# A change to a kernel

A Trainium2 kernel in Tile. Each change is traced through the code before it is run; then its result is given, and at the end why.

## The inputs

From the reference program:

~~~python
kernel_name = 'mk_prb_d1_jaxref_r2_d10c29'
_drawn_inputs = setup_inputs
def setup_inputs(seed: int=0):
    np.random.seed(seed)
    _w = jnp.asarray
    def _L0_attn_setup():
        import jax, jax.numpy as jnp
        import numpy as np
        B, S, D, H = (4, 1024, 512, 16)
        HD = D // H
        key = jax.random.key(seed)
        ks = jax.random.split(key, 5)
        s = 1.0 / np.sqrt(D)
        return {'x': jax.random.normal(ks[0], (B, S, D), dtype=jnp.float32), 'W_attn': jax.random.normal(ks[1], (D, 3 * D), dtype=jnp.float32) * s, 'b_attn': jnp.zeros((3 * D,), dtype=jnp.float32), 'W_proj': jax.random.normal(ks[2], (D, D), dtype=jnp.float32) * s, 'b_proj': jnp.zeros((D,), dtype=jnp.float32)}
    _L0_attn_in = _L0_attn_setup()
    def _L0_ffn_setup():
        import jax, jax.numpy as jnp
        import numpy as np
        BLOCK = 16
        _GRID = jnp.array([0.0, 0.5, 1.0, 1.5, 2.0, 3.0, 4.0, 6.0], dtype=jnp.float32)
        _MID = jnp.array([0.25, 0.75, 1.25, 1.75, 2.5, 3.5, 5.0], dtype=jnp.float32)
        def fp4_quant_dequant(x):
            shape = x.shape
            xb = x.reshape(shape[:-1] + (shape[-1] // BLOCK, BLOCK))
            scale = jnp.max(jnp.abs(xb), axis=-1, keepdims=True) / 6.0
            scale = jnp.maximum(scale, jnp.float32(1e-12))
            xn = xb / scale
            idx = jnp.searchsorted(_MID, jnp.abs(xn))
            q = _GRID[idx] * jnp.sign(xn) * scale
            return q.reshape(shape)
        def fp4_linear(x, w):
            xq = fp4_quant_dequant(x)
            wq = fp4_quant_dequant(w)
            return jnp.einsum('bsk,nk->bsn', xq, wq)
        key = jax.random.key(seed)
        k1, k2, k3, k4 = jax.random.split(key, 4)
        H, I = (512, 1408)
        x = jax.random.normal(k1, (4, 2048, H), dtype=jnp.float32)
        w_gate = jax.random.normal(k2, (I, H), dtype=jnp.float32) * 0.02
        w_up = jax.random.normal(k3, (I, H), dtype=jnp.float32) * 0.02
        w_down = jax.random.normal(k4, (H, I), dtype=jnp.float32) * 0.02
        return {'x': x, 'w_gate': w_gate, 'w_up': w_up, 'w_down': w_down}
    _L0_ffn_in = _L0_ffn_setup()
    _d = {'L0_attn_x': _L0_attn_in['x'], 'L0_attn_W_attn': _L0_attn_in['W_attn'], 'L0_attn_b_attn': _L0_attn_in['b_attn'], 'L0_attn_W_proj': _L0_attn_in['W_proj'], 'L0_attn_b_proj': _L0_attn_in['b_proj'], 'L0_ffn_w_gate': _L0_ffn_in['w_gate'], 'L0_ffn_w_up': _L0_ffn_in['w_up'], 'L0_ffn_w_down': _L0_ffn_in['w_down']}
    _x0 = _d['L0_attn_x']
    _d['L0_attn_x'] = jax.random.normal(jax.random.fold_in(jax.random.key(seed), 1), (8, 1024, 512), dtype=_x0.dtype)
    del _x0
    return _d
def setup_inputs(seed=0):
    import zlib
    import numpy as np
    out = dict(_drawn_inputs(seed))
    spreads = {'L0_attn_b_attn': (0.0, 0.1), 'L0_attn_b_proj': (0.0, 0.1)}
    factors = {}
    for name, (base, spread) in spreads.items():
        noise = np.random.default_rng([zlib.crc32(name.encode()), seed]).standard_normal(out[name].shape)
        drawn = base * np.exp(spread * noise) if base else spread * noise
        out[name] = jnp.asarray(drawn.astype(out[name].dtype))
    for name, factor in factors.items():
        out[name] = (out[name] * factor).astype(out[name].dtype)
    return out
~~~

## The kernel

This version passes the check below.

~~~python
import itertools
from contextlib import ExitStack
import concourse.bass as bass
import concourse.tile as tile
from concourse import mybir
from concourse.masks import make_causal_mask, make_identity
from concourse._compat import with_exitstack
F32 = mybir.dt.float32
F32R = mybir.dt.float32r
BF16 = mybir.dt.bfloat16
I32 = mybir.dt.int32
AF = mybir.ActivationFunctionType
ALU = mybir.AluOpType
AX = mybir.AxisListType
PSUM = bass.MemoryType.PSUM
DRAM = bass.MemoryType.DRAM
P = 128
HEADS = 16
BLOCK = 16
EPS = 1e-5
MASKED = -1e30
@with_exitstack
def kernel_body(
    ctx: ExitStack,
    tc: tile.TileContext,
    x: bass.AP,
    w_attn: bass.AP,
    b_attn: bass.AP,
    w_proj: bass.AP,
    b_proj: bass.AP,
    w_gate: bass.AP,
    w_up: bass.AP,
    w_down: bass.AP,
    out: bass.AP,
):
    nc = tc.nc
    B, S, D = x.shape
    I = w_gate.shape[0]
    HD = D // HEADS
    NC = D // P
    NI = I // P
    NT = S // P
    QT = 2
    QW = QT * P
    HPC = P // HD
    HU = 2
    NU = HEADS // HU
    assert NU == NT
    QG = 4
    W = QG * P
    VW = HD + 1
    AHEAD = 10
    LAG = 8
    SCALE = HD**-0.5
    CW = 4 * P
    chunks = [(c, min(CW, I - c)) for c in range(0, I, CW)]
    const = ctx.enter_context(tc.tile_pool(name="const", bufs=1))
    p1 = ctx.enter_context(tc.tile_pool(name="p1", bufs=1))
    p2 = ctx.enter_context(tc.tile_pool(name="p2", bufs=2))
    p3 = ctx.enter_context(tc.tile_pool(name="p3", bufs=3))
    p4 = ctx.enter_context(tc.tile_pool(name="p4", bufs=4))
    p5 = ctx.enter_context(tc.tile_pool(name="p5", bufs=5))
    p8 = ctx.enter_context(tc.tile_pool(name="p8", bufs=8))
    dram = ctx.enter_context(tc.tile_pool(name="dram", bufs=4, space=DRAM))
    ps_g = ctx.enter_context(tc.tile_pool(name="ps_g", bufs=6, space=PSUM))
    ps_a = ctx.enter_context(tc.tile_pool(name="ps_a", bufs=1, space=PSUM))
    ident = const.tile([P, P], F32, name="ident")
    make_identity(nc, ident)
    mask = const.tile([P, P], F32, name="mask")
    make_causal_mask(nc, mask, mask_val=MASKED)
    power = const.tile([P, 1], F32, name="power")
    nc.gpsimd.memset(power, -0.5)
    pick_f = p1.tile([P, HPC, P], F32, name="full")
    pick = const.tile([P, HPC, P], F32R, name="pick")
    nc.gpsimd.memset(pick_f, 0.0)
    for k in range(HPC):
        nc.gpsimd.memset(pick_f[k * HD : (k + 1) * HD, k, :], 1.0)
    nc.vector.tensor_copy(pick, pick_f)
    shifts = []
    for k in range(2):
        sh = const.tile([P, QG, P], F32, name=f"shift{k}")
        nc.gpsimd.memset(sh, 0.0)
        shifts.append(sh)
    v_out = const.tile([P, QT, HEADS // 2, VW], F32, name="v")
    nc.gpsimd.memset(v_out, 1.0)
    bqk = const.tile([P, 2, NC], F32, name="bqk")
    bv = const.tile([P, NC], F32, name="bv")
    bp = const.tile([P, D], F32, name="bp")
    wgT = const.tile([P, NC, I], F32, name="wgT")
    wuT = const.tile([P, NC, I], F32, name="wuT")
    wdT = const.tile([P, NI, D], F32, name="wdT")
    wa_in = w_attn.rearrange("(c p) f -> p c f", p=P)
    wp_in = w_proj.rearrange("(c p) f -> p c f", p=P)
    clock = [0.0]
    waiting_list = []
    class Later:
        def __init__(self, us, action):
            self.due, self.action = clock[0] + us, action
            waiting_list.append(self)
        def now(self):
            if self.action is not None:
                action, self.action = self.action, None
                action()
    def passed(us):
        clock[0] += us
        for entry in [e for e in waiting_list if e.due <= clock[0]]:
            waiting_list.remove(entry)
            entry.now()
    class Ring:
        def __init__(self, pool, name, src, count=None):
            self.pool, self.name, self.src, self.count = pool, name, src, count
            self.cols = itertools.cycle(range(0, src.shape[2], 2 * P))
            self.loaded = []
        def load(self):
            if self.count is not None:
                self.count -= 1
                if self.count < 0:
                    return
            col = next(self.cols)
            w = self.pool.tile([P, NC, 2 * P], F32, name=self.name)
            nc.sync.dma_start(out=w, in_=self.src[:, :, col : col + 2 * P])
            self.loaded.append(w)
        def take(self):
            return self.loaded.pop(0)
    ring_a = Ring(p2, "wa", wa_in, B * NT // QT * 3 * D // (2 * P))
    ring_p = Ring(p1, "wp", wp_in)
    def load_biases():
        nc.sync.dma_start(out=bv, in_=b_attn[2 * D : 3 * D].rearrange("(c p) -> p c", p=P))
        nc.sync.dma_start(out=bp, in_=b_proj.partition_broadcast(P))
        wide = p1.tile([P, NC, P], F32, name="xqT")
        nc.vector.tensor_copy(wide, bv.unsqueeze(2).broadcast_to([P, NC, P]))
        for half in range(2):
            wp = ring_p.take()
            pb = ps_g.tile([P, 2 * P], F32, name="g")
            for c in range(NC):
                nc.tensor.matmul(pb, lhsT=wide[:, c, :], rhs=wp[:, c, :], start=(c == 0), stop=(c == NC - 1))
            cols = slice(half * 2 * P, (half + 1) * 2 * P)
            nc.vector.tensor_tensor(bp[:, cols], pb, bp[:, cols], ALU.add)
            ring_p.load()
    def quantised(src, w, xs, spreader=None):
        nb = w // BLOCK
        blocks = lambda a: a.rearrange("p (n e) -> p n e", e=BLOCK)
        spread = lambda a: a.unsqueeze(2).broadcast_to([P, nb, BLOCK])
        scale = p4.tile([P, CW // BLOCK], F32, name="scale")[:, :nb]
        inv = p4.tile([P, CW // BLOCK], F32, name="inv")[:, :nb]
        nc.vector.tensor_reduce(scale, blocks(src), AX.X, ALU.max, apply_absolute_value=True)
        nc.vector.tensor_scalar(scale, scale, 1.0 / 6.0, 1e-12, ALU.mult, ALU.max)
        nc.vector.reciprocal(inv, scale)
        nc.vector.tensor_scalar_mul(inv, inv, 1.0 - 2.0**-24)
        step = p2.tile([P, CW], F32, name="step")[:, :w]
        spreader = spreader or nc.vector
        spreader.tensor_tensor(blocks(xs), blocks(src), spread(inv), ALU.mult)
        nc.vector.tensor_scalar(
            step.bitcast(I32), xs.bitcast(I32), 0x7F800000, None, ALU.bitwise_and
        )
        nc.vector.tensor_scalar(step, step, 1.0, 1.5 * 2.0**22, ALU.max, ALU.mult)
        nc.vector.tensor_tensor(xs, xs, step, ALU.add)
        nc.vector.tensor_tensor(xs, xs, step, ALU.subtract)
        spreader.tensor_tensor(blocks(xs), blocks(xs), spread(scale), ALU.mult)
        return xs
    def transposed(dst, src, n, engine):
        pt = ps_g.tile([P, 512], F32, name="g")
        for i in range(n):
            nc.tensor.transpose(pt[:, i * P : (i + 1) * P], src[:, i * P : (i + 1) * P], ident)
        engine(dst, pt[:, : n * P].rearrange("p (n e) -> p n e", e=P))
    def weights_quantised():
        pieces = []
        for src, dst in ((w_gate, wgT), (w_up, wuT), (w_down, wdT)):
            rows, cols = src.shape
            for r in range(0, rows, P):
                for c in range(0, cols, CW):
                    pieces.append((src, dst, r, c, min(CW, cols - c)))
        def load(src, dst, r, c, w):
            raw = p3.tile([P, CW], F32, name="hid")[:, :w]
            nc.sync.dma_start(out=raw, in_=src[r : r + P, c : c + w])
            return raw
        loaded = [load(*piece) for piece in pieces[:2]]
        done = []
        for k, piece in enumerate(pieces):
            if k + 2 < len(pieces):
                loaded.append(load(*pieces[k + 2]))
            raw = loaded.pop(0)
            done.append((piece, quantised(raw, piece[4], raw, nc.gpsimd)))
            yield 0.0
            if k > 0 or k == len(pieces) - 1:
                for (_, dst, r, c, w), wq in done[: 2 if k == len(pieces) - 1 else 1]:
                    transposed(dst[:, c // P : (c + w) // P, r : r + P], wq, w // P, nc.scalar.copy)
                done.pop(0)
            yield 0.5
    def load_tokens(tl):
        tl.xt = p2.tile([P, D], F32, name="xt")
        nc.sync.dma_start(out=tl.xt, in_=x[tl.b, tl.t * P : (tl.t + 1) * P, :])
    def normed(tl):
        xt = tl.xt
        stats = p4.tile([P, 6], F32, name="stats")
        mv = p4.tile([P, 2], F32, name="mv")
        rstd = p4.tile([P, 1], F32, name="rstd")
        nc.vector.bn_stats(stats, xt)
        nc.vector.bn_aggr(mv, stats)
        nc.vector.tensor_scalar_add(rstd, mv[:, 1:2], EPS)
        nc.gpsimd.tensor_tensor(rstd, rstd, power, ALU.pow)
        nc.vector.tensor_scalar(xt, xt, mv[:, 0:1], rstd, ALU.subtract, ALU.mult)
        if tl.n >= NT:
            tl.xs = quantised(xt, D, p1.tile([P, CW], F32, name="xs"))
    def prepare(tl):
        i = tl.t % QT
        if i == 0:
            tl.batch.xnT = p1.tile([P, NC, QW], F32, name="xnT")
        transposed(tl.batch.xnT[:, :, i * P : (i + 1) * P], tl.xt, NC, nc.scalar.copy)
        yield 0.5
        if tl.n >= NT:
            yield from keep_quantised(tl, tl.xs)
        if tl.n + 2 < N:
            load_tokens(tiles[tl.n + 2])
        if tl.n + 1 < N:
            normed(tiles[tl.n + 1])
        if i == QT - 1:
            yield from project(tl.batch, tl.t // QT)
    def prepare_late(tl):
        xt = p3.tile([P, D], F32, name="res")
        nc.sync.dma_start(out=xt, in_=x[tl.b, tl.t * P : (tl.t + 1) * P, :])
        tl.xt = xt
        yield 0.5
        normed(tl)
        xq = quantised(tl.xt, D, tl.xt)
        yield 2.0
        yield from keep_quantised(tl, xq)
    kept = []
    stored = []
    def settle(entries):
        while entries:
            entries.pop().now()
    def keep_quantised(tl, xq):
        settle(kept)
        xqT = p1.tile([P, NC, P], F32, name="xqT")
        transposed(xqT, xq, NC, nc.scalar.copy)
        tl.xq = dram.tile([P, NC, P], F32, name="xq_kept", bufs=AHEAD + LAG + 4)
        kept.append(Later(2.0, lambda: nc.sync.dma_start(out=tl.xq, in_=xqT)))
        yield 0.5
    def project(batch, g):
        xnT = batch.xnT
        for s in range(2):
            for f in range(0, NC, 2):
                wa = ring_a.take()
                pq = ps_g.tile([P, 2, QW], F32, name="g")
                for j in range(2):
                    for c in range(NC):
                        nc.tensor.matmul(
                            pq[:, j, :],
                            lhsT=wa[:, c, j * P : (j + 1) * P],
                            rhs=xnT[:, c, :],
                            start=(c == 0),
                            stop=(c == NC - 1),
                        )
                ring_a.load()
                settle(stored)
                full = p1.tile([P, 2, QW], F32, name="full")
                for j in range(2):
                    nc.scalar.activation(
                        full[:, j, :],
                        pq[:, j, :],
                        AF.Identity,
                        bias=bqk[:, s, f + j : f + j + 1],
                        scale=SCALE if s == 0 else 1.0,
                    )
                high = p1.tile([P, 2, QW], F32R, name="high")
                low = p1.tile([P, 2, QW], F32R, name="low")
                nc.vector.tensor_copy(high, full)
                nc.vector.tensor_tensor(low, full, high.bitcast(F32), ALU.subtract)
                def store(s=s, f=f, high=high, low=low):
                    for piece, part in ((0, high), (1, low)):
                        nc.sync.dma_start(
                            out=batch.qk[s, piece, f : f + 2, :, g * QW : (g + 1) * QW].rearrange("f p t -> p f t"),
                            in_=part.bitcast(F32),
                        )
                stored.append(Later(4.0, store))
                yield 3.4
        for f in range(0, NC, 2):
            wa = ring_a.take()
            pv = ps_g.tile([P, QT, 2 * P], F32, name="g")
            for i in range(QT):
                for c in range(NC):
                    nc.tensor.matmul(
                        pv[:, i, :],
                        lhsT=xnT[:, c, i * P : (i + 1) * P],
                        rhs=wa[:, c, :],
                        start=(c == 0),
                        stop=(c == NC - 1),
                    )
            ring_a.load()
            settle(stored)
            nc.scalar.copy(v_out[:, :, :, :HD], pv.rearrange("p i (h d) -> p i h d", d=HD))
            def store(h0=f * HPC):
                nc.sync.dma_start(
                    out=batch.v[g * QT : (g + 1) * QT, :, h0 : h0 + HEADS // 2, :].rearrange("t p h e -> p t h e"),
                    in_=v_out,
                )
            stored.append(Later(3.0, store))
            yield 3.4
    def load_half(un, h):
        f, r0 = un.u * HU // HPC, un.u * HU % HPC
        for name, s, pieces, lst in (("qs", 0, (0, 0, 1, 1), un.qs), ("ks", 1, (0, 1, 0, 1), un.ks)):
            tl = p5.tile([P, HU, W], F32R, name=name)
            for g, piece in enumerate(pieces):
                nc.sync.dma_start(
                    out=tl.bitcast(F32)[g * HD : (g + 1) * HD],
                    in_=un.batch.qk[s, piece, f, r0 * HD : (r0 + HU) * HD, h * W : (h + 1) * W].rearrange(
                        "(r d) t -> d r t", d=HD
                    ),
                )
            lst.append(tl)
    def load_values(un):
        for h in range(2):
            v = p4.tile([P, QG, HU, VW], F32, name="vs")
            nc.sync.dma_start(
                out=v,
                in_=un.batch.v[h * QG : (h + 1) * QG, :, un.u * HU : (un.u + 1) * HU, :].rearrange("t p h e -> p t h e"),
            )
            un.vs.append(v)
    def maxima(un):
        NK = NT * HU
        neg = p2.tile([P, NK], F32, name="neg")
        more = p2.tile([P, NK // 2], F32, name="more")
        for t in range(NT):
            Q, i = t // QG, t % QG
            for r in range(HU):
                k = t * HU + r
                for h in range(Q + 1):
                    n = W if h < Q else (i + 1) * P
                    sc = ps_g.tile([P, W], F32, name="g")
                    nc.tensor.matmul(
                        sc[:, :n],
                        lhsT=un.qs[Q][:, r, i * P : (i + 1) * P],
                        rhs=un.ks[h][:, r, :n],
                        start=True,
                        stop=True,
                    )
                    if h == Q:
                        nc.vector.tensor_tensor(sc[:, n - P : n], sc[:, n - P : n], mask, ALU.add)
                    dst = neg[:, k : k + 1] if h == 0 else more[:, k - NK // 2 : k - NK // 2 + 1]
                    nc.vector.tensor_reduce(dst, sc[:, :n], AX.X, ALU.max, negate=True)
                    yield n * 0.00044
        nc.vector.tensor_tensor(neg[:, NK // 2 :], neg[:, NK // 2 :], more, ALU.min)
        high = p2.tile([P, NK], F32R, name="neg_high")
        nc.vector.tensor_copy(high, neg)
        sh = shifts[un.n % 2]
        parts = sh.rearrange("p i (q r e) -> p q i r e", q=2, e=HD)
        as_parts = lambda a: a.rearrange("p (q i r) -> p q i r", q=2, r=HU)
        for q in range(2):
            nc.vector.tensor_copy(parts[:, q, :, :, 0], as_parts(high.bitcast(F32))[:, q])
            nc.vector.tensor_tensor(
                parts[:, q, :, :, 1], as_parts(neg)[:, q], as_parts(high.bitcast(F32))[:, q], ALU.subtract
            )
        yield 0.6
        pt = ps_g.tile([P, W], F32, name="g")
        for i in range(QG):
            nc.tensor.transpose(pt[:, i * P : (i + 1) * P], sh[:, i, :], ident)
        un.shT = p2.tile([P, W], F32R, name="shT")
        nc.scalar.copy(un.shT, pt)
        yield 0.5
    def weigh(un):
        f, r0 = un.u * HU // HPC, un.u * HU % HPC
        for Q in range(2):
            y = ps_a.tile([P, W], F32, name="y")
            last = (Q + 1) * QG - 1
            waiting = []
            def weighted():
                spent = 0.35
                for j, r, pr, q0 in waiting:
                    h, jj = j // QG, j % QG
                    nc.tensor.matmul(
                        y[r * 2 * HD : r * 2 * HD + VW, q0:],
                        lhsT=un.vs[h][:, jj, r, :],
                        rhs=pr[:, q0:],
                        start=(j == 0),
                        stop=(j == last),
                        skip_group_check=True,
                    )
                    spent += (W - q0) * 0.00088
                return spent
            for j in range(last + 1):
                h, jj = j // QG, j % QG
                q0 = jj * P if h == Q else 0
                fresh = []
                for r in range(HU):
                    w = ps_g.tile([P, W], F32, name="g")
                    nc.tensor.matmul(
                        w[:, q0:], lhsT=pick[:, Q * HU + r, :], rhs=un.shT[:, q0:], start=True, stop=False
                    )
                    nc.tensor.matmul(
                        w[:, q0:],
                        lhsT=un.ks[h][:, r, jj * P : (jj + 1) * P],
                        rhs=un.qs[Q][:, r, q0:],
                        start=False,
                        stop=True,
                    )
                    pr = p8.tile([P, W], F32, name="pr")
                    nc.scalar.activation(pr[:, q0:], w[:, q0:], AF.Exp)
                    if h == Q:
                        nc.gpsimd.affine_select(
                            out=pr[:, q0 : q0 + P],
                            in_=pr[:, q0 : q0 + P],
                            compare_op=ALU.is_ge,
                            fill=0.0,
                            base=0,
                            pattern=[[1, P]],
                            channel_multiplier=-1,
                        )
                    fresh.append((j, r, pr, q0))
                yield (W - q0) * 0.00044 * 4
                if j % 2 == 1 and waiting:
                    yield weighted()
                    waiting = []
                waiting += fresh
            yield weighted()
            yu = p2.tile([P, W], F32, name="yu")
            for r in range(HU):
                nc.scalar.copy(yu[r * 2 * HD : r * 2 * HD + VW, :], y[r * 2 * HD : r * 2 * HD + VW, :])
            def store(Q=Q, yu=yu):
                for r in range(HU):
                    rows = (r0 + r) * HD
                    nc.sync.dma_start(
                        out=un.batch.y[f, rows : rows + HD, Q * W : (Q + 1) * W],
                        in_=yu[r * 2 * HD : r * 2 * HD + HD, :],
                    )
                    nc.sync.dma_start(
                        out=un.batch.sums[un.u, r : r + 1, Q * W : (Q + 1) * W],
                        in_=yu[r * 2 * HD + HD : r * 2 * HD + VW, :],
                    )
                if Q == 1:
                    Later(8.0, invert)
            Later(4.0, store)
            yield 0.0
        def invert():
            flat = HU * S // P
            over = lambda a: a.rearrange("r (p e) -> (r p) e", e=flat)
            z = p2.tile([P, flat], F32, name="z")
            nc.sync.dma_start(out=z, in_=over(un.batch.sums[un.u]))
            nc.vector.reciprocal(z, z)
            Later(12.0, lambda: nc.sync.dma_start(out=over(un.batch.inverses[un.u]), in_=z))
    def load(tl):
        tl.xqT = p3.tile([P, NC, P], F32, name="xqT_in")
        nc.sync.dma_start(out=tl.xqT, in_=tl.xq)
    def network(tiles):
        def turn(job):
            job.hqT = p2.tile([P, CW // P, P], F32, name="hqT")
            transposed(job.hqT[:, : job.w // P, :], job.hq, job.w // P, nc.scalar.copy)
            yield 0.5
        def down(job):
            tl = job.tl
            if job.i0 == 0:
                tl.acc = ps_a.tile([P, D], F32, name="acc")
                tl.xr = p3.tile([P, D], F32, name="res")
                nc.sync.dma_start(out=tl.xr, in_=x[tl.b, tl.t * P : (tl.t + 1) * P, :])
                nc.gpsimd.tensor_tensor(tl.xr, tl.xr, bp, ALU.add)
            for j in range(job.w // P):
                i = job.i0 // P + j
                nc.tensor.matmul(
                    tl.acc, lhsT=job.hqT[:, j, :], rhs=wdT[:, i, :], start=(i == 0), stop=(i == NI - 1)
                )
                if j % 2 == 1 or j == job.w // P - 1:
                    yield 0.86 * (j % 2 + 1)
            if i == NI - 1:
                xr = tl.xr
                nc.vector.tensor_tensor(xr, tl.acc, xr, ALU.add)
                tl.part = dram.tile([P, D], F32, name="part_kept", bufs=NT + 8)
                tl.stored = Later(8.0, lambda: nc.sync.dma_start(out=tl.part, in_=xr))
            yield 0.1
        def product(job, wT):
            job.g = ps_g.tile([P, CW], F32, name="g")
            for c in range(NC):
                nc.tensor.matmul(
                    job.g[:, : job.w],
                    lhsT=job.tl.xqT[:, c, :],
                    rhs=wT[:, c, job.i0 : job.i0 + job.w],
                    start=(c == 0),
                    stop=(c == NC - 1),
                )
                if c % 2 == 1:
                    yield 1.7 * job.w / CW
        def gated(job):
            job.hid = p3.tile([P, CW], F32, name="hid")[:, : job.w]
            nc.scalar.activation(job.hid, job.g[:, : job.w], AF.Silu)
        def hidden(job):
            nc.vector.tensor_tensor(job.hid, job.hid, job.g[:, : job.w], ALU.mult)
            job.hq = quantised(job.hid, job.w, job.hid)
        def jobs():
            for tl, following in zip(tiles, tiles[1:] + [None]):
                if following is not None:
                    Later(4.0, lambda following=following: load(following))
                for i0, w in chunks:
                    yield Job(tl, i0, w)
        stream = jobs()
        older = []
        while True:
            pair = [job for job in (next(stream, None), next(stream, None)) if job is not None]
            if not pair and not older:
                return
            for job in pair:
                yield from product(job, wgT)
            for job in pair:
                gated(job)
            if older:
                yield from down(older[0])
            for k, job in enumerate(pair):
                yield from product(job, wuT)
                hidden(job)
                if k == 0 and older[1:]:
                    yield from turn(older[1])
            if older[1:]:
                if not pair:
                    yield from turn(older[1])
                yield from down(older[1])
            if pair:
                yield 0.5
                yield from turn(pair[0])
            older = pair
    resident = []
    def finish(tl):
        t = tl.t
        def load_part():
            tl.stored.now()
            part = p3.tile([P, D], F32, name="res")
            nc.sync.dma_start(out=part, in_=tl.part)
            return part
        yT = p1.tile([P, NC, P], F32, name="yT")
        nc.sync.dma_start(out=yT, in_=tl.batch.y[:, :, t * P : (t + 1) * P].rearrange("f p t -> p f t"))
        inv = p1.tile([P, NC, P], F32, name="inv_y")
        for r in range(HPC):
            nc.sync.dma_start(
                out=inv[r * HD : (r + 1) * HD],
                in_=tl.batch.inverses.rearrange("u h t -> (u h) t")
                .rearrange("(f r) t -> r f t", r=HPC)[r, :, t * P : (t + 1) * P]
                .partition_broadcast(HD),
            )
        nc.vector.tensor_tensor(yT, yT, inv, ALU.mult)
        yield 3.0
        part = load_part() if tl.part is not None else None
        for half in range(2):
            po = ps_g.tile([P, 2 * P], F32, name="g")
            cols = slice(half * 2 * P, (half + 1) * 2 * P)
            wp = resident[half] if resident else ring_p.take()
            for c in range(NC):
                nc.tensor.matmul(po, lhsT=yT[:, c, :], rhs=wp[:, c, :], start=(c == 0), stop=(c == NC - 1))
            if not resident:
                ring_p.load()
            if part is None:
                part = load_part()
            nc.vector.tensor_tensor(part[:, cols], po, part[:, cols], ALU.add)
            yield 1.7
        Later(6.0, lambda: nc.sync.dma_start(out=out[tl.b, t * P : (t + 1) * P, :], in_=part))
    class Batch:
        def __init__(self):
            self.qk = dram.tile([2, 2, NC, P, S], F32, name="qk_kept")
            self.v = dram.tile([NT, P, HEADS, VW], F32, name="v_kept")
            self.y = dram.tile([NC, P, S], F32, name="y_kept")
            self.sums = dram.tile([NU, HU, S], F32, name="sums_kept")
            self.inverses = dram.tile([NU, HU, S], F32, name="inv_kept")
    class Job:
        def __init__(self, tl, i0, w):
            self.tl, self.i0, self.w = tl, i0, w
    class Tile:
        def __init__(self, n):
            self.n, self.b, self.t = n, n // NT, n % NT
            self.part = None
    class Unit:
        def __init__(self, n):
            self.n, self.b, self.u = n, n // NU, n % NU
            self.qs, self.ks, self.vs = [], [], []
    def run(step):
        for cost in step:
            passed(cost)
    def merge(streams):
        live = [[0.0, total, step] for step, total in streams]
        while live:
            s = min(live, key=lambda s: s[0] / s[1])
            try:
                cost = next(s[2])
                s[0] += cost
                passed(cost)
            except StopIteration:
                live.remove(s)
    def up_to(step, total, over=[0.0]):
        total += over[0]
        spent = 0.0
        while spent < total:
            cost = next(step, None)
            if cost is None:
                return
            spent += cost
            yield cost
        over[0] = total - spent
    N = B * NT
    tiles = [Tile(n) for n in range(N)]
    units = [Unit(n) for n in range(N)]
    batches = []
    def begin(n):
        tl = tiles[n]
        if tl.t == 0:
            batches.append(Batch())
        tl.batch = batches[tl.b]
        return prepare(tl)
    with tc.manual_schedule(
        engines={mybir.EngineType.PE, mybir.EngineType.Activation, mybir.EngineType.SP}
    ):
        load_tokens(tiles[0])
        load_tokens(tiles[1])
        nc.sync.dma_start(out=bqk, in_=b_attn[0 : 2 * D].rearrange("(s c p) -> p s c", p=P, c=NC))
        nc.vector.tensor_scalar_mul(bqk[:, 0, :], bqk[:, 0, :], SCALE)
        ring_a.load()
        ring_a.load()
        normed(tiles[0])
        PIECES = sum((w.shape[0] // P) * -(-w.shape[1] // CW) for w in (w_gate, w_up, w_down))
        EARLY = PIECES // 2
        weights_steps = weights_quantised()
        head = itertools.chain(*[begin(n) for n in range(NT)])
        merge([(head, 10.7 * NT), (up_to(weights_steps, EARLY * 0.5, [0.0]), EARLY * 0.5)])
        for un in units:
            un.batch = None
        for n in range(3):
            units[n].batch = batches[0]
        ring_p.load()
        for n, h in ((0, 0), (0, 1), (1, 0)):
            load_half(units[n], h)
        load_values(units[0])
        net = network(tiles)
        TILE = sum(2 * 3.4 * w / CW + w / P * 0.86 + 0.85 for _, w in chunks)
        def first_maxima():
            yield 3.0
            yield from maxima(units[0])
        merge([(itertools.chain(begin(NT), begin(NT + 1)), 22.0), (first_maxima(), 8.0)])
        load_biases()
        late = [0.01]
        for n in range(N):
            if n == N - AHEAD + 1:
                for half in range(2):
                    wp = p2.tile([P, NC, 2 * P], F32, name="wa")
                    nc.sync.dma_start(out=wp, in_=wp_in[:, :, half * 2 * P : (half + 1) * 2 * P])
                    resident.append(wp)
            streams = []
            if n + 2 < N:
                units[n + 2].batch = batches[units[n + 2].b]
            def loads(n=n):
                if n + 1 < N:
                    load_half(units[n + 1], 1)
                if n + 2 < N:
                    load_half(units[n + 2], 0)
                if n + 1 < N:
                    load_values(units[n + 1])
            Later(1.0, loads)
            if n + AHEAD < N:
                streams.append((begin(n + AHEAD), 21.5 if n % QT == QT - 1 else 4.0))
            if n >= LAG + 2:
                streams.append((finish(tiles[n - LAG - 2]), 6.4))
            streams.append((weigh(units[n]), 19.0))
            if n >= LAG:
                streams.append((up_to(net, TILE), TILE))
            else:
                part = (PIECES - EARLY) / LAG * 0.5
                streams.append((up_to(weights_steps, part, late), part))
                if n == LAG - 1:
                    Later(20.0, lambda: load(tiles[0]))
                for tl in tiles[n * NT // LAG : (n + 1) * NT // LAG]:
                    streams.append((prepare_late(tl), 1.5))
            if n + 1 < N:
                streams.append((maxima(units[n + 1]), 6.5))
            merge(streams)
        for n in range(N, N + LAG):
            some = [finish(tiles[m]) for m in ([n - LAG - 2] if n == N else []) + [n - LAG - 1]]
            merge([(up_to(net, TILE), TILE), (itertools.chain(*some), 6.4 * len(some))])
        end = finish(tiles[N - 1])
        passed(next(end))
        run(net)
        run(end)
        passed(100.0)
_INS = [
    "L0_attn_x",
    "L0_attn_W_attn",
    "L0_attn_b_attn",
    "L0_attn_W_proj",
    "L0_attn_b_proj",
    "L0_ffn_w_gate",
    "L0_ffn_w_up",
    "L0_ffn_w_down",
]
_OUTS = [((8, 1024, 512), "float32")]
def kernel(**inputs):
    import numpy as _np
    import concourse.bacc as _bacc
    import concourse.tile as _tile
    from concourse import mybir as _mybir
    from concourse.bass_utils import run_bass_kernel_spmd as _run
    nc = _bacc.Bacc("TRN2", target_bir_lowering=False, num_devices=1)
    arrays, args = {}, []
    for name in _INS:
        a = _np.ascontiguousarray(inputs[name])
        arrays[f"in_{name}_dram"] = a
        args.append(nc.dram_tensor(f"in_{name}_dram", a.shape, _mybir.dt.from_np(a.dtype), kind="ExternalInput").ap())
    for i, (shape, dtype) in enumerate(_OUTS):
        dt = _mybir.dt.from_np(_np.dtype(dtype))
        args.append(nc.dram_tensor(f"out_{i}_dram", shape, dt, kind="ExternalOutput").ap())
    with _tile.TileContext(nc) as tc:
        kernel_body(tc, *args)
    r = _run(nc, [arrays], core_ids=[0])
    got = tuple(r.results[0][f"out_{i}_dram"] for i in range(len(_OUTS)))
    return got[0]
~~~

## The check

Each version is built for the chip and then run in the instruction-level simulator with its race detector on. The run must end, and the outputs must be finite and agree with the reference within bounds. A version can fail by a data race, a semaphore race, a deadlock, NaN or inf, wrong values, a read of memory that it has not written, or a refusal by the build. The simulator fills memory that was never written with NaN and refuses most reads of bytes that still belong to an earlier tile. Tile gives a tile its slot at its first write; tiles of one tag take their slots in the order in which the code first writes them, while other ready work may be reordered; a deadlock over slots is found when the kernel is built.

## Change 1, to the kernel above

~~~diff
--- before.py
+++ after.py
@@ -48,7 +48,6 @@
     assert NU == NT
     QG = 4
     W = QG * P
-    VW = HD + 1
     AHEAD = 10
     LAG = 8
     SCALE = HD**-0.5
@@ -76,13 +75,15 @@
     for k in range(HPC):
         nc.gpsimd.memset(pick_f[k * HD : (k + 1) * HD, k, :], 1.0)
     nc.vector.tensor_copy(pick, pick_f)
+    ones = const.tile([P, HD], F32, name="ones")
+    nc.gpsimd.memset(ones, 1.0)
+    zeros = p1.tile([P, W], F32, name="high")
+    nc.gpsimd.memset(zeros, 0.0)
     shifts = []
     for k in range(2):
-        sh = const.tile([P, QG, P], F32, name=f"shift{k}")
-        nc.gpsimd.memset(sh, 0.0)
+        sh = const.tile([P, W], F32R, name=f"shT{k}")
+        nc.vector.tensor_copy(sh, zeros)
         shifts.append(sh)
-    v_out = const.tile([P, QT, HEADS // 2, VW], F32, name="v")
-    nc.gpsimd.memset(v_out, 1.0)
     bqk = const.tile([P, 2, NC], F32, name="bqk")
     bv = const.tile([P, NC], F32, name="bv")
     bp = const.tile([P, D], F32, name="bp")
@@ -147,7 +148,7 @@
         nc.vector.tensor_scalar(scale, scale, 1.0 / 6.0, 1e-12, ALU.mult, ALU.max)
         nc.vector.reciprocal(inv, scale)
         nc.vector.tensor_scalar_mul(inv, inv, 1.0 - 2.0**-24)
-        step = p2.tile([P, CW], F32, name="step")[:, :w]
+        step = p1.tile([P, CW], F32, name="step")[:, :w]
         spreader = spreader or nc.vector
         spreader.tensor_tensor(blocks(xs), blocks(src), spread(inv), ALU.mult)
         nc.vector.tensor_scalar(
@@ -264,7 +265,7 @@
                         scale=SCALE if s == 0 else 1.0,
                     )
                 high = p1.tile([P, 2, QW], F32R, name="high")
-                low = p1.tile([P, 2, QW], F32R, name="low")
+                low = full.bitcast(F32R)
                 nc.vector.tensor_copy(high, full)
                 nc.vector.tensor_tensor(low, full, high.bitcast(F32), ALU.subtract)
                 def store(s=s, f=f, high=high, low=low):
@@ -289,11 +290,11 @@
                     )
             ring_a.load()
             settle(stored)
-            nc.scalar.copy(v_out[:, :, :, :HD], pv.rearrange("p i (h d) -> p i h d", d=HD))
-            def store(h0=f * HPC):
+            v_out = p1.tile([P, QT, 2 * P], F32, name="full")
+            nc.scalar.copy(v_out, pv)
+            def store(f=f, v_out=v_out):
                 nc.sync.dma_start(
-                    out=batch.v[g * QT : (g + 1) * QT, :, h0 : h0 + HEADS // 2, :].rearrange("t p h e -> p t h e"),
-                    in_=v_out,
+                    out=batch.v[g * QT : (g + 1) * QT, :, f * P : (f + 2) * P].rearrange("t p e -> p t e"), in_=v_out
                 )
             stored.append(Later(3.0, store))
             yield 3.4
@@ -311,20 +312,19 @@
             lst.append(tl)
     def load_values(un):
         for h in range(2):
-            v = p4.tile([P, QG, HU, VW], F32, name="vs")
+            v = p4.tile([P, QG, HU * HD], F32, name="vs")
+            cols = slice(un.u * HU * HD, (un.u + 1) * HU * HD)
             nc.sync.dma_start(
-                out=v,
-                in_=un.batch.v[h * QG : (h + 1) * QG, :, un.u * HU : (un.u + 1) * HU, :].rearrange("t p h e -> p t h e"),
+                out=v, in_=un.batch.v[h * QG : (h + 1) * QG, :, cols].rearrange("t p e -> p t e")
             )
             un.vs.append(v)
     def maxima(un):
-        NK = NT * HU
-        neg = p2.tile([P, NK], F32, name="neg")
-        more = p2.tile([P, NK // 2], F32, name="more")
+        NK = QG * HU
+        neg = p2.tile([P, 3, NK], F32, name="neg")
         for t in range(NT):
             Q, i = t // QG, t % QG
             for r in range(HU):
-                k = t * HU + r
+                k = i * HU + r
                 for h in range(Q + 1):
                     n = W if h < Q else (i + 1) * P
                     sc = ps_g.tile([P, W], F32, name="g")
@@ -337,46 +337,64 @@
                     )
                     if h == Q:
                         nc.vector.tensor_tensor(sc[:, n - P : n], sc[:, n - P : n], mask, ALU.add)
-                    dst = neg[:, k : k + 1] if h == 0 else more[:, k - NK // 2 : k - NK // 2 + 1]
-                    nc.vector.tensor_reduce(dst, sc[:, :n], AX.X, ALU.max, negate=True)
+                    nc.vector.tensor_reduce(neg[:, Q + h, k : k + 1], sc[:, :n], AX.X, ALU.max, negate=True)
                     yield n * 0.00044
-        nc.vector.tensor_tensor(neg[:, NK // 2 :], neg[:, NK // 2 :], more, ALU.min)
-        high = p2.tile([P, NK], F32R, name="neg_high")
-        nc.vector.tensor_copy(high, neg)
-        sh = shifts[un.n % 2]
-        parts = sh.rearrange("p i (q r e) -> p q i r e", q=2, e=HD)
-        as_parts = lambda a: a.rearrange("p (q i r) -> p q i r", q=2, r=HU)
+        nc.vector.tensor_tensor(neg[:, 1, :], neg[:, 1, :], neg[:, 2, :], ALU.min)
+        high = p2.tile([P, 2, NK], F32R, name="neg_high")
+        stat = p2.tile([P, 2, 2, HU, QG], F32, name="stat")
+        by_head = lambda a: a.rearrange("p (i r) -> p r i", r=HU)
+        nc.vector.tensor_copy(high, neg[:, :2, :])
         for q in range(2):
-            nc.vector.tensor_copy(parts[:, q, :, :, 0], as_parts(high.bitcast(F32))[:, q])
-            nc.vector.tensor_tensor(
-                parts[:, q, :, :, 1], as_parts(neg)[:, q], as_parts(high.bitcast(F32))[:, q], ALU.subtract
-            )
+            nc.vector.tensor_copy(stat[:, 0, q], by_head(high.bitcast(F32)[:, q, :]))
+            nc.vector.tensor_tensor(stat[:, 1, q], by_head(neg[:, q, :]), stat[:, 0, q], ALU.subtract)
         yield 0.6
+        rows = 2 * 2 * NK
         pt = ps_g.tile([P, W], F32, name="g")
-        for i in range(QG):
-            nc.tensor.transpose(pt[:, i * P : (i + 1) * P], sh[:, i, :], ident)
-        un.shT = p2.tile([P, W], F32R, name="shT")
-        nc.scalar.copy(un.shT, pt)
-        yield 0.5
+        nc.tensor.transpose(pt[:rows, :P], stat.rearrange("p e q r i -> p (e q r i)"), ident)
+        statT = p2.tile([rows, P], F32, name="statT")
+        nc.scalar.copy(statT, pt[:rows, :P])
+        yield 0.3
+        def store():
+            un.shift = dram.tile([2, 2, HU, W], F32, name="shift_kept")
+            nc.sync.dma_start(out=un.shift.rearrange("e q r (i p) -> (e q r i) p", p=P), in_=statT)
+            Later(2.5, load)
+        def load():
+            un.shT = shifts[un.n % 2]
+            for q in range(2):
+                for r in range(HU):
+                    row = (q * HU + r) * HD
+                    nc.sync.dma_start(out=un.shT.bitcast(F32)[row : row + 2, :], in_=un.shift[:, q, r, :])
+        Later(2.0, store)
     def weigh(un):
         f, r0 = un.u * HU // HPC, un.u * HU % HPC
         for Q in range(2):
             y = ps_a.tile([P, W], F32, name="y")
             last = (Q + 1) * QG - 1
             waiting = []
+            sums = [p1.tile([P, W], F32, name=f"sum{r}") for r in range(HU)]
+            def summed(group):
+                for r in range(HU):
+                    prs = [(pr, q0) for _, s, pr, q0 in group if s == r]
+                    if group[0][0] == 0:
+                        nc.gpsimd.tensor_tensor(sums[r], prs[0][0], prs[1][0], ALU.add)
+                    else:
+                        for pr, q0 in prs:
+                            nc.gpsimd.tensor_tensor(sums[r][:, q0:], sums[r][:, q0:], pr[:, q0:], ALU.add)
             def weighted():
                 spent = 0.35
                 for j, r, pr, q0 in waiting:
                     h, jj = j // QG, j % QG
+                    row = (j % 2 * HU + r) * HD
                     nc.tensor.matmul(
-                        y[r * 2 * HD : r * 2 * HD + VW, q0:],
-                        lhsT=un.vs[h][:, jj, r, :],
+                        y[row : row + HD, q0:],
+                        lhsT=un.vs[h][:, jj, r * HD : (r + 1) * HD],
                         rhs=pr[:, q0:],
-                        start=(j == 0),
-                        stop=(j == last),
+                        start=(j < 2),
+                        stop=(j >= last - 1),
                         skip_group_check=True,
+                        tile_position=(0, row),
                     )
-                    spent += (W - q0) * 0.00088
+                    spent += (W - q0) * 0.00044
                 return spent
             for j in range(last + 1):
                 h, jj = j // QG, j % QG
@@ -406,38 +424,56 @@
                             pattern=[[1, P]],
                             channel_multiplier=-1,
                         )
-                    fresh.append((j, r, pr, q0))
+                    if j == 1 and q0 > 0:
+                        nc.gpsimd.memset(pr[:, :q0], 0.0)
+                    fresh.append((j, r, pr, 0 if j < 2 else q0))
                 yield (W - q0) * 0.00044 * 4
                 if j % 2 == 1 and waiting:
                     yield weighted()
                     waiting = []
                 waiting += fresh
-            yield weighted()
+                if j % 2 == 1:
+                    summed(waiting)
+            yield 0.8
+            spent = weighted()
+            z = ps_g.tile([P, W // 2], F32, name="g")
+            for r in range(HU):
+                for half in range(2):
+                    row = (r * 2 + half) * HD
+                    nc.tensor.matmul(
+                        z[row : row + HD, :],
+                        lhsT=ones,
+                        rhs=sums[r][:, half * W // 2 : (half + 1) * W // 2],
+                        start=True,
+                        stop=True,
+                        skip_group_check=True,
+                        tile_position=(0, row),
+                    )
+            yield spent + 0.45
             yu = p2.tile([P, W], F32, name="yu")
-            for r in range(HU):
-                nc.scalar.copy(yu[r * 2 * HD : r * 2 * HD + VW, :], y[r * 2 * HD : r * 2 * HD + VW, :])
-            def store(Q=Q, yu=yu):
-                for r in range(HU):
-                    rows = (r0 + r) * HD
+            nc.scalar.copy(yu, y)
+            zs = p2.tile([P, W // 2], F32, name="zs")
+            nc.scalar.copy(zs, z)
+            def store(Q=Q, yu=yu, zs=zs):
+                rows = slice(r0 * HD, (r0 + HU) * HD)
+                for part in range(2):
                     nc.sync.dma_start(
-                        out=un.batch.y[f, rows : rows + HD, Q * W : (Q + 1) * W],
-                        in_=yu[r * 2 * HD : r * 2 * HD + HD, :],
+                        out=un.batch.y[part, f, rows, Q * W : (Q + 1) * W],
+                        in_=yu[part * HU * HD : (part + 1) * HU * HD, :],
                     )
-                    nc.sync.dma_start(
-                        out=un.batch.sums[un.u, r : r + 1, Q * W : (Q + 1) * W],
-                        in_=yu[r * 2 * HD + HD : r * 2 * HD + VW, :],
-                    )
+                for g in range(2 * HU):
+                    nc.sync.dma_start(out=un.batch.sums[un.u, Q, g : g + 1, :], in_=zs[g * HD : g * HD + 1, :])
                 if Q == 1:
                     Later(8.0, invert)
             Later(4.0, store)
             yield 0.0
         def invert():
             flat = HU * S // P
-            over = lambda a: a.rearrange("r (p e) -> (r p) e", e=flat)
             z = p2.tile([P, flat], F32, name="z")
-            nc.sync.dma_start(out=z, in_=over(un.batch.sums[un.u]))
+            nc.sync.dma_start(out=z, in_=un.batch.sums[un.u].rearrange("q g (p e) -> (q g p) e", e=flat))
             nc.vector.reciprocal(z, z)
-            Later(12.0, lambda: nc.sync.dma_start(out=over(un.batch.inverses[un.u]), in_=z))
+            inverses = un.batch.inverses[un.u].rearrange("q r (p e) -> (q r p) e", e=flat)
+            Later(12.0, lambda: nc.sync.dma_start(out=inverses, in_=z))
     def load(tl):
         tl.xqT = p3.tile([P, NC, P], F32, name="xqT_in")
         nc.sync.dma_start(out=tl.xqT, in_=tl.xq)
@@ -523,16 +559,21 @@
             part = p3.tile([P, D], F32, name="res")
             nc.sync.dma_start(out=part, in_=tl.part)
             return part
-        yT = p1.tile([P, NC, P], F32, name="yT")
-        nc.sync.dma_start(out=yT, in_=tl.batch.y[:, :, t * P : (t + 1) * P].rearrange("f p t -> p f t"))
+        cols = slice(t * P, (t + 1) * P)
+        parts = []
+        for part in range(2):
+            yT = p1.tile([P, NC, P], F32, name=f"yT{part}")
+            nc.sync.dma_start(out=yT, in_=tl.batch.y[part, :, :, cols].rearrange("f p t -> p f t"))
+            parts.append(yT)
+        yT, more = parts
         inv = p1.tile([P, NC, P], F32, name="inv_y")
+        heads = tl.batch.inverses.rearrange("(f u) q r t -> q u r f t", u=HPC // HU)
         for r in range(HPC):
             nc.sync.dma_start(
                 out=inv[r * HD : (r + 1) * HD],
-                in_=tl.batch.inverses.rearrange("u h t -> (u h) t")
-                .rearrange("(f r) t -> r f t", r=HPC)[r, :, t * P : (t + 1) * P]
-                .partition_broadcast(HD),
+                in_=heads[t // QG, r // HU, r % HU, :, t % QG * P : (t % QG + 1) * P].partition_broadcast(HD),
             )
+        nc.vector.tensor_tensor(yT, yT, more, ALU.add)
         nc.vector.tensor_tensor(yT, yT, inv, ALU.mult)
         yield 3.0
         part = load_part() if tl.part is not None else None
@@ -552,10 +593,10 @@
     class Batch:
         def __init__(self):
             self.qk = dram.tile([2, 2, NC, P, S], F32, name="qk_kept")
-            self.v = dram.tile([NT, P, HEADS, VW], F32, name="v_kept")
-            self.y = dram.tile([NC, P, S], F32, name="y_kept")
-            self.sums = dram.tile([NU, HU, S], F32, name="sums_kept")
-            self.inverses = dram.tile([NU, HU, S], F32, name="inv_kept")
+            self.v = dram.tile([NT, P, D], F32, name="v_kept")
+            self.y = dram.tile([2, NC, P, S], F32, name="y_kept")
+            self.sums = dram.tile([NU, 2, 2 * HU, W // 2], F32, name="sums_kept")
+            self.inverses = dram.tile([NU, 2, HU, W], F32, name="inv_kept")
     class Job:
         def __init__(self, tl, i0, w):
             self.tl, self.i0, self.w = tl, i0, w
@@ -566,7 +607,7 @@
     class Unit:
         def __init__(self, n):
             self.n, self.b, self.u = n, n // NU, n % NU
-            self.qs, self.ks, self.vs = [], [], []
+            self.qs, self.ks, self.vs, self.shT = [], [], [], None
     def run(step):
         for cost in step:
             passed(cost)
@@ -638,6 +679,8 @@
                     nc.sync.dma_start(out=wp, in_=wp_in[:, :, half * 2 * P : (half + 1) * 2 * P])
                     resident.append(wp)
             streams = []
+            while units[n].shT is None:
+                passed(0.5)
             if n + 2 < N:
                 units[n + 2].batch = batches[units[n + 2].b]
             def loads(n=n):
@@ -652,7 +695,7 @@
                 streams.append((begin(n + AHEAD), 21.5 if n % QT == QT - 1 else 4.0))
             if n >= LAG + 2:
                 streams.append((finish(tiles[n - LAG - 2]), 6.4))
-            streams.append((weigh(units[n]), 19.0))
+            streams.append((weigh(units[n]), 18.0))
             if n >= LAG:
                 streams.append((up_to(net, TILE), TILE))
             else:
@@ -663,7 +706,7 @@
                 for tl in tiles[n * NT // LAG : (n + 1) * NT // LAG]:
                     streams.append((prepare_late(tl), 1.5))
             if n + 1 < N:
-                streams.append((maxima(units[n + 1]), 6.5))
+                streams.append((maxima(units[n + 1]), 7.0))
             merge(streams)
         for n in range(N, N + LAG):
             some = [finish(tiles[m]) for m in ([n - LAG - 2] if n == N else []) + [n - LAG - 1]]
~~~

### Trace

**Step 1. Hunks in order.**
- Constants: `VW` and `v_out` go. `ones` [128,32] arrives. `zeros` borrows p1 tag `high`. `shifts` become two F32R [128,512] tiles.
- `quantised`: `step` moves from p2 to p1.
- `project`: `low` becomes `full.bitcast(F32R)`, and values are staged in tag `full`.
- `load_values`: `vs` loses the ones column.
- `maxima`: `neg` is [128,3,8]. `stat` has 32 columns, one transpose, `statT` [32,128], DRAM `shift_kept`, then four DMAs of two rows each into `shT`.
- `weigh`: adds p1 tiles `sum0`/`sum1`, GpSimd `summed`, y rows split by parity of j, a `z` product in `ps_g`, and `zs`.
- `store`, `invert`, `finish`, `Batch`: new layouts for y, sums and inverses.
- Driver: waits until `units[n].shT` is set; stream weights change.

**Step 2. Constants and space.** `zeros` is 2048 bytes, as is `high`; its readers, the two `tensor_copy(sh, zeros)`, are traced before `project` writes `high`. Bytes per partition leaving: v 2112, low 2048, one step buffer 2048, p2 shT 4096. Arriving: sums 4096, zs 2048, the second yT 2048, ones 128, statT 1024, stat 256. The total falls.

**Step 3. Can `low` over `full` lose data?** `tensor_tensor(low, full, high...)` works in place at equal addresses with the same element order, after `high` was copied from `full`. The store reads `low` later. The next `full`, or the `v_out` that shares its tag, is written only after `settle(stored)`, which issues that DMA. The order of slots is sound.

**Step 4. Maxima indices.** t=0: Q=0, i=0, writes `neg[:,0,0]` and `[:,0,1]`. t=4: Q=1, h=0 writes plane 1 and h=1 plane 2, k=0,1. t=7: k=6,7. All 24 columns are written before the `min` of planes 1 and 2. `stat[:,0,q]` is [128,2,4], and `by_head` gives the same shape. The transpose has a 128-partition input, 32 columns, output `pt[:32,:128]`; the copy reads exactly those rows.

**Step 5. Shift round trip.** Rows of `statT` run (e q r i); the DRAM tile [2,2,2,512] flattened as `(e q r i) p` has the same order. `load` fills rows row and row+1 with row = (q*2+r)*32. `pick[:, Q*HU+r, :]` is 1 on exactly that group of 32, and the other 30 rows are zero from the initial copy. High plus remainder is therefore added. Does anybody read `shT` too early? `while units[n].shT is None: passed(0.5)` forces the loads to be traced before `weigh(n)`, and the pending `Later` of 2.0 then 2.5 ends the loop. The remainder is no longer rounded to F32R, but any tiny shift error scales numerator and denominator alike.

**Step 6. PV product.** For j=0 and r=0,1 rows are 0 and 32; for j=1 they are 64 and 96. `start=(j < 2)` begins four groups in four different quadrants; the Trainium skill's PSUM page makes the zero region bank × quadrant, so they do not clear each other. For Q=0, j=1 the true q0 is 128. `memset(pr[:, :q0], 0.0)` fills columns 0..127 and the entry carries q0=0, so the whole width is started. Stops fall at j=last-1 and j=last. The copy of all 128 rows of `y` then reads written data.

**Step 7. Does `summed` see pairs (0,1), (2,3)?** Its first branch needs `group[0][0] == 0` and two entries per head. The lines around it:
`if j % 2 == 1 and waiting:` / `yield weighted()` / `waiting = []` / `waiting += fresh` / `if j % 2 == 1: summed(waiting)`.
- j=0: the test is false; waiting = [(0,0),(0,1)]; no call to `summed`.
- j=1: the test is true; `weighted()` consumes the j=0 entries; waiting becomes []; `fresh`, reset for every j, adds [(1,0),(1,1)]. `summed` gets only j=1.
- In `summed`, `group[0][0]` is 1, so the else branch runs: `nc.gpsimd.tensor_tensor(sums[r][:, q0:], sums[r][:, q0:], pr[:, q0:], ALU.add)` with q0=0.
- j=2: waiting = [j1, j2]; no call. j=3: both are weighted, waiting=[j3], and `summed` gets j=3 alone.
- For Q=1, last trip j=7: the group is j=7 alone.

The initialising branch, which alone writes `sums` without reading it, never runs in any unit.

**Step 8. Does anyone else write `sum0` or `sum1` first?** Search of the names: `sums = [p1.tile(... name=f"sum{r}")]`, the two branches, and the `z` matmul's rhs. No memset, no DMA. Tags `sum0` and `sum1` belong to no other tile, so at units[0], Q=0 the in-place add has an input that is never-written memory on all 512 columns. The instruction's own output cannot serve as an earlier write. In later units the slot would still carry the preceding tile's bytes.

**Step 9. Consequences.** Every even j is also absent from the denominator, so even zero-filled memory would give wrong ratios. If that read were let through, the NaN fill would reach `z`, `zs`, the sums in DRAM, the reciprocal and the output.

**Step 10. Remaining places.** `z` [128,256]: rows (r*2+half)*32 are 0,32,64,96, one quadrant each, N=256, within a bank. `zs[g*32]` goes to sums row g = r*2+half, so flat (q, r, half, 256) equals (q, r, 512), which `inverses` uses. `invert` has 2*4*16=128 partitions of 16; the inverse view is 2*2*32=128. `finish`: heads `(f u)` with u=2, head r at [t//4, r//2, r%2], matches f = u//2. `y[part]` takes rows 0..63 or 64..127; their sum joins odd and even j. GpSimd touches only SBUF here. `pr`: at j=3 the live ones are j1, j2 and j3, six of eight slots. `sum` slots: the `z` matmuls are traced before the next Q's first write. No slot cycle appears.

**Step 11. Weighing.** One fault is certain on every schedule: the first GpSimd add of units[0] reads `sum0` before anything wrote it. Whether it is named as an unwritten read or as the NaN found there is the only doubt; the cause is an unwritten read, and it comes ahead of any comparison of values. The forecast is a failure by reading unwritten memory, with NaN the nearest alternative.

Verdict before the run: it reads memory that it has not written, or goes out of bounds (chance of passing: 2 in 100).

### Result

The version read memory that it had not written, or went out of bounds.

~~~text
RuntimeError: Attempt to read data for sbuf tensor sum0_1419 (id: 254) accessed memory that's uninitialized
~~~

## Trying a fix

Steps 7 and 8 found this fault: the message's sum0 is the tile for r=0, read by the in-place add at j=1 before any write. Moving the flush to even j keeps both members of each pair for summed; clearing the tile alone would still omit even j.

~~~diff
--- before.py
+++ after.py
@@ -429,5 +429,5 @@
                     fresh.append((j, r, pr, 0 if j < 2 else q0))
                 yield (W - q0) * 0.00044 * 4
-                if j % 2 == 1 and waiting:
+                if j % 2 == 0 and waiting:
                     yield weighted()
                     waiting = []
~~~

At j=1 the group holds j=0 and j=1, so prs has two full-width entries and initialises each sum. Later pairs are added once; the final weighted call consumes the last pair. The live pr tiles reach six when j=2 is traced and four after its flush, within eight slots. The remaining risk is a layout, timing or slot fault in the change that the first message hid; the index checks found none. Chance of passing: 88 in 100.

The patched version passed the check.

The run confirms that every pair now reaches `summed` whole; the patched version was not run on a chip. The patch cures the fault and gives up no part of the change. Only the flush points move. A separate list for `summed`, filled beside `waiting`, would also do. The forecast's "four after its flush" is false: two `pr` tiles remain after the flush at j=2, and j=3 brings them to four.

## Why change 1 failed

The deciding rule is the check's own: an add's read of memory that was never written is refused, and the output of an in-place add is no earlier write.

The flush line also stands in the passing kernel. There the denominator came through the ones column of `v_out` in the same matmul as the values, so grouping did not matter.

By the code a chip would be harmed too (not run): the denominator would start from whatever the slot holds.

The trace in hindsight. Step 7 decided it, by running the first trips by hand; step 8 closed it by showing that nothing else writes the tag. Recounted: 10304 bytes leave and 9600 arrive in the list of step 2; 24 columns of `neg` are written; `stat` has 32 columns; `invert` covers 2*4*16 = 128 partitions and the inverse view 2*2*32 = 128. Six `pr` tiles are live at j=3 in the failing version; in the patched version the six come at j=2.

The result settles the doubt of step 11: the check stops at the unwritten read rather than at NaN. The missing even j of step 9 is a second effect of the same line, and the patched version does not have it. No step rested on left-out lines.

To carry over. When a change adds a second consumer to a list that is filled and flushed inside a loop, run the first trips by hand to see which entries the list holds at the new call. Check that the branch that initialises the accumulator is ever reached.
